# Prologue reordering (input loads, transposes, first projections, LoRA preparation) and in-place final output tiles

A Trainium2 kernel in raw Bass, reviewed for correctness before it was run.

## The reference

~~~python
import numpy as np
import jax
import jax.numpy as jnp
def _softmax(x, axis=-1):
    return jax.nn.softmax(x, axis=axis)
def _gelu(x):
    return jax.nn.gelu(x, approximate=True)
def _silu(x):
    return jax.nn.silu(x)
def _sigmoid(x):
    return jax.nn.sigmoid(x)
def _layernorm(x, axis=-1, eps=1e-05):
    m = jnp.mean(x, axis=axis, keepdims=True)
    v = jnp.var(x, axis=axis, keepdims=True)
    return (x - m) / jnp.sqrt(v + eps)
def _scatter_add(tgt, idx, src, axis=0):
    return tgt.at[idx].add(src)
def _segment_sum(src, seg, n):
    return jax.ops.segment_sum(src, seg, n)
kernel_name = 'mk_recurrent_d1_jaxref_r8_d2db1f'
def setup_inputs(seed: int=0):
    np.random.seed(seed)
    _w = jnp.asarray
    def _L0_attn_setup():
        import jax, jax.numpy as jnp
        import numpy as np
        import math
        HIDDEN = 512
        NUM_HEADS = 32
        HEAD_DIM = HIDDEN // NUM_HEADS
        SCALE = 1.0 / HEAD_DIM
        def _alibi_slopes(n_heads: int) -> np.ndarray:
            cp2 = 2 ** math.floor(math.log2(n_heads))
            base = 2 ** (-2 ** (-(math.log2(cp2) - 3)))
            slopes = base ** np.arange(1, cp2 + 1, dtype=np.float32)
            if cp2 != n_heads:
                extra_base = 2 ** (-2 ** (-(math.log2(2 * cp2) - 3)))
                n_rem = min(cp2, n_heads - cp2)
                extra = extra_base ** np.arange(1, 1 + 2 * n_rem, 2, dtype=np.float32)
                slopes = np.concatenate([slopes, extra])
            return slopes.astype(np.float32)
        key = jax.random.key(seed)
        k1, k2, k3, k4, k5 = jax.random.split(key, 5)
        B, S = (2, 256)
        return {'hidden_states': jax.random.normal(k1, (B, S, HIDDEN), dtype=jnp.float32), 'w_attn': jax.random.normal(k2, (HIDDEN, 3 * HIDDEN), dtype=jnp.float32) * 0.02, 'b_attn': jnp.zeros((3 * HIDDEN,), dtype=jnp.float32), 'w_proj': jax.random.normal(k3, (HIDDEN, HIDDEN), dtype=jnp.float32) * 0.02, 'b_proj': jnp.zeros((HIDDEN,), dtype=jnp.float32)}
    _L0_attn_in = _L0_attn_setup()
    def _L0_ffn_setup():
        import jax, jax.numpy as jnp
        import numpy as np
        B, T, D_IN, D_OUT = (8, 256, 512, 512)
        N_LORAS, RANK = (16, 32)
        SCALING = 1.0
        key = jax.random.key(seed)
        ks = jax.random.split(key, 8)
        std = 1.0 / D_IN ** 0.5
        x = jax.random.normal(ks[0], (B, T, D_IN), dtype=jnp.float32)
        idx = jax.random.randint(ks[1], (B,), 0, N_LORAS)
        gate = jax.nn.one_hot(idx, N_LORAS, dtype=jnp.float32)
        kernel = jax.random.normal(ks[2], (D_IN, D_OUT), dtype=jnp.float32) * std
        bias = jnp.zeros((D_OUT,), dtype=jnp.float32)
        lora_A = jax.random.normal(ks[3], (N_LORAS, RANK, D_IN), dtype=jnp.float32) * std
        lora_B = jax.random.normal(ks[4], (N_LORAS, D_OUT, RANK), dtype=jnp.float32) * 0.01
        lora_A_shared = jax.random.normal(ks[5], (RANK, D_IN), dtype=jnp.float32) * std
        lora_B_shared = jax.random.normal(ks[6], (D_OUT, RANK), dtype=jnp.float32) * 0.01
        return {'x': x, 'gate': gate, 'kernel': kernel, 'bias': bias, 'lora_A': lora_A, 'lora_B': lora_B, 'lora_A_shared': lora_A_shared, 'lora_B_shared': lora_B_shared}
    _L0_ffn_in = _L0_ffn_setup()
    _d = {'L0_attn_hidden_states': _L0_attn_in['hidden_states'], 'L0_attn_w_attn': _L0_attn_in['w_attn'], 'L0_attn_b_attn': _L0_attn_in['b_attn'], 'L0_attn_w_proj': _L0_attn_in['w_proj'], 'L0_attn_b_proj': _L0_attn_in['b_proj'], 'L0_ffn_gate': _L0_ffn_in['gate'], 'L0_ffn_kernel': _L0_ffn_in['kernel'], 'L0_ffn_bias': _L0_ffn_in['bias'], 'L0_ffn_lora_A': _L0_ffn_in['lora_A'], 'L0_ffn_lora_B': _L0_ffn_in['lora_B'], 'L0_ffn_lora_A_shared': _L0_ffn_in['lora_A_shared'], 'L0_ffn_lora_B_shared': _L0_ffn_in['lora_B_shared']}
    _x0 = _d['L0_attn_hidden_states']
    _d['L0_attn_hidden_states'] = jax.random.normal(jax.random.fold_in(jax.random.key(seed), 1), (2, 1024, 512), dtype=_x0.dtype)
    del _x0
    return _d
def reference(L0_attn_hidden_states, L0_attn_w_attn, L0_attn_b_attn, L0_attn_w_proj, L0_attn_b_proj, L0_ffn_gate, L0_ffn_kernel, L0_ffn_bias, L0_ffn_lora_A, L0_ffn_lora_B, L0_ffn_lora_A_shared, L0_ffn_lora_B_shared):
    def _L0_attn_ref(hidden_states, w_attn, b_attn, w_proj, b_proj):
        import jax, jax.numpy as jnp
        import numpy as np
        import math
        HIDDEN = 512
        NUM_HEADS = 32
        HEAD_DIM = HIDDEN // NUM_HEADS
        SCALE = 1.0 / HEAD_DIM
        def _alibi_slopes(n_heads: int) -> np.ndarray:
            cp2 = 2 ** math.floor(math.log2(n_heads))
            base = 2 ** (-2 ** (-(math.log2(cp2) - 3)))
            slopes = base ** np.arange(1, cp2 + 1, dtype=np.float32)
            if cp2 != n_heads:
                extra_base = 2 ** (-2 ** (-(math.log2(2 * cp2) - 3)))
                n_rem = min(cp2, n_heads - cp2)
                extra = extra_base ** np.arange(1, 1 + 2 * n_rem, 2, dtype=np.float32)
                slopes = np.concatenate([slopes, extra])
            return slopes.astype(np.float32)
        B, S, _ = hidden_states.shape
        H, D = (NUM_HEADS, HEAD_DIM)
        qkv = hidden_states @ w_attn + b_attn
        q, k, v = jnp.split(qkv, 3, axis=-1)
        q = q.reshape(B, S, H, D)
        k = k.reshape(B, S, H, D)
        v = v.reshape(B, S, H, D)
        scores = jnp.einsum('bqhd,bkhd->bhqk', q, k) * SCALE
        slopes = jnp.asarray(_alibi_slopes(H))
        pos = jnp.arange(S)
        rel = pos[None, :] - pos[:, None]
        bias = slopes[:, None, None] * rel[None, :, :]
        causal = rel <= 0
        scores = jnp.where(causal[None, None], scores + bias[None], -jnp.inf)
        attn = jax.nn.softmax(scores, axis=-1)
        out = jnp.einsum('bhqk,bkhd->bqhd', attn, v).reshape(B, S, HIDDEN)
        return out @ w_proj + b_proj
    def _L0_ffn_ref(x, gate, kernel, bias, lora_A, lora_B, lora_A_shared, lora_B_shared):
        import jax, jax.numpy as jnp
        import numpy as np
        B, T, D_IN, D_OUT = (8, 256, 512, 512)
        N_LORAS, RANK = (16, 32)
        SCALING = 1.0
        base_out = jnp.matmul(x, kernel) + bias
        b = gate.shape[0]
        x_flat = x.reshape(b, -1, x.shape[-1])
        A_eff = jnp.einsum('bn,nri->bri', gate, lora_A)
        B_eff = jnp.einsum('bn,nor->bor', gate, lora_B)
        Ax = jnp.einsum('bri,bti->btr', A_eff, x_flat)
        delta_flat = jnp.einsum('bor,btr->bto', B_eff, Ax)
        Ax_s = jnp.einsum('ri,bti->btr', lora_A_shared, x_flat)
        delta_flat = delta_flat + jnp.einsum('or,btr->bto', lora_B_shared, Ax_s)
        delta = delta_flat.reshape(x.shape[:-1] + (kernel.shape[-1],))
        return base_out + (SCALING * delta).astype(base_out.dtype)
    x = L0_attn_hidden_states
    xn = _layernorm(x, axis=-1)
    s = _L0_attn_ref(xn, L0_attn_w_attn, L0_attn_b_attn, L0_attn_w_proj, L0_attn_b_proj)
    g = _silu(_L0_ffn_ref(xn, L0_ffn_gate, L0_ffn_kernel, L0_ffn_bias, L0_ffn_lora_A, L0_ffn_lora_B, L0_ffn_lora_A_shared, L0_ffn_lora_B_shared))
    x = x + s * g
    return x
_drawn_inputs = setup_inputs
def setup_inputs(seed=0):
    import zlib
    import numpy as np
    out = dict(_drawn_inputs(seed))
    spreads = {'L0_attn_b_attn': (0.0, 0.304), 'L0_attn_b_proj': (0.0, 0.1), 'L0_ffn_bias': (0.0, 2.0)}
    factors = {'L0_ffn_gate': 8.0,
     'L0_ffn_lora_A': 8.0,
     'L0_ffn_lora_B': 8.0,
     'L0_ffn_lora_A_shared': 29.329,
     'L0_ffn_lora_B_shared': 29.511,
     'L0_ffn_kernel': 8.0}
    for name, (base, spread) in spreads.items():
        noise = np.random.default_rng([zlib.crc32(name.encode()), seed]).standard_normal(out[name].shape)
        drawn = base * np.exp(spread * noise) if base else spread * noise
        out[name] = jnp.asarray(drawn.astype(out[name].dtype))
    for name, factor in factors.items():
        out[name] = (out[name] * factor).astype(out[name].dtype)
    return out
~~~

## The kernel before

This version passed the check below.

Parts that the change does not touch are left out, as marked.

~~~python
from contextlib import ExitStack
import concourse.bass as bass
from concourse import mybir
F32 = mybir.dt.float32
BF16 = mybir.dt.bfloat16
ALU = mybir.AluOpType
AX = mybir.AxisListType
ACT = mybir.ActivationFunctionType
P = 128
BATCH, SEQ, HID = 2, 1024, 512
TOK = BATCH * SEQ
HEADS = 32
HD = HID // HEADS
KT = HID // P
HG = 4
DT_HEADS = P // HD
DTS = HEADS // DT_HEADS
STEPS = 4
CH = 512
CHUNKS = SEQ // CH
QT = SEQ // P
CT = CH // P
PIECES = 3
PROD = 6 * HD
ALIBI0 = PROD
NEGMAX0 = PROD + PIECES
ROWS_MAX = NEGMAX0
ROWS_ALL = NEGMAX0 + PIECES
Q_PIECES = [0, 0, 0, 1, 1, 2]
K_PIECES = [0, 1, 2, 0, 1, 0]
SCALE = 1.0 / HD
NEG = -3.0e38
EPS = 1e-5
VC = 2 * HD
LORAS, RANK, GROUPS = 16, 32, 8
GTOK = TOK // GROUPS
NR = LORAS * RANK
RC = 2 * RANK
UNITS = [(c, kb) for c in range(CHUNKS) for kb in range(CT * (c + 1))]
NU = len(UNITS)
MAXES = [(h, t, c) for h in range(HG) for t in range(QT) for c in range(t // CT + 1)]
NM = len(MAXES)
PER_UNIT = NM // NU
HALF_U, HALF_M = NU // 2, NM // 2
PER_FFN = 5
FIRST_MAXES = [(0, i) for i in range(NM)] + [(1, i) for i in range(HALF_M)]
NT = TOK // P
NEG_AT = -(-NM // PER_FFN)
FILL = {0: [("qk", 0, 0)], 1: [("qk", 0, 1)], 2: [("qk", 0, 2), ("qk", 0, 3)],
        3: [("qk", 1, 0)], 4: [("qk", 1, 1)], 5: [("qk", 1, 2)], 6: [("qk", 1, 3)],
        7: [("neg",)], 8: [("v", 0)], 9: [("v", 1)], 10: [("v", 2), ("v", 3)]}
LATE = (3, 7, 8)
EMPTY = {3: ("qk", 0), 7: ("qk", 1), 8: ("neg",), 11: ("v",)}
# ... lines 54 to 65 left out
class Plan:
    def __init__(self, u, last):
        after = STEPS - 1 - u if last else STEPS
        self.near, self.far = after >= 1, after >= 2
# ... lines 70 to 81 left out
def attention_and_gate(nc, x, w_qk, w_v, b_qk, b_v, w_proj, b_proj, gate, w_ffn, b_ffn, lora_a, lora_b,
                       lora_as, lora_bs, ident_d, identb_d, mask_d, maskb_d, alibi_d, pick_d, ones_d, out):
    ctx = ExitStack()
    with ctx:
        def sb(name, shape, dt):
            return ctx.enter_context(nc.sbuf_tensor(name, shape, dt))
        def sem(name):
            return ctx.enter_context(nc.semaphore(name))
        sums_d = nc.dram_tensor("sums_d", [HEADS, TOK], F32, kind="Internal").ap()
        inv_d = nc.dram_tensor("inv_d", [HEADS, TOK], F32, kind="Internal").ap()
        g_d = nc.dram_tensor("g_d", [TOK, HID], F32, kind="Internal").ap()
# ... lines 93 to 95 left out
        ks = [sb(f"ks{i}", [P, HG, SEQ], BF16) for i in range(STEPS)]
        va = [sb(f"va{b}", [P, QT, DT_HEADS, VC], F32) for b in range(BATCH)]
        probs = [sb(f"probs{i}", [P, HG, CH], F32) for i in range(3)]
        wqk = [sb(f"wqk{g}", [P, KT, P], F32) for g in range(2)]
        wv = sb("wv", [P, KT, P], F32)
        bqk = [sb(f"bqk{g}", [P, 1], F32) for g in range(2)]
        qk = sb("qk", [P, SEQ], F32)
        pieces = sb("pieces", [P, PIECES, SEQ], BF16)
        raw = [sb(f"raw{c}", [P, CH], F32) for c in range(CHUNKS)]
        mask = sb("mask", [P, CH], F32)
        maskb = sb("maskb", [P, P], BF16)
        ident = sb("ident", [P, P], F32)
        identb = sb("identb", [P, P], BF16)
        junk = sb("junk", [P, 2, CH], BF16)
        tops = sb("tops", [P, CHUNKS, HG * QT], F32)
        top = sb("top", [P, HG * QT], F32)
        toprest = sb("toprest", [P, HG * QT], F32)
        negmax = sb("negmax", [P, PIECES, HG * QT], BF16)
        negmaxT = sb("negmaxT", [PIECES * HG * QT, P], BF16)
        bv = sb("bv", [P, KT], F32)
        stats = sb("stats", [P, 4, 6], F32)
        meanvar = sb("meanvar", [P, 4, 2], F32)
        std = sb("std", [P, 4], F32)
        rstd = sb("rstd", [P, 4], F32)
        small = sb("small", [P, 352], F32)
        las = sb("las", [RANK, HID], F32)
        lbsT = sb("lbsT", [RANK, HID], F32)
        bfb = sb("bfb", [P, HID], F32)
        def pb(name, shape):
            return ctx.enter_context(nc.psum_tensor(name, shape, F32))
        mxp = [pb(f"mxp{i}", [P, CH]) for i in range(2)]
        stp = [pb(f"stp{i}", [P, 2, CH]) for i in range(2)]
        accp = pb("accp", [P, CH])
        miscp = pb("miscp", [P, CH])
        ring = [stp[0][:, 0, :], stp[0][:, 1, :], stp[1][:, 0, :], stp[1][:, 1, :]]
        s_ident = sem("s_ident")
        s_const = sem("s_const")
        s_ones = sem("s_ones")
        s_x = [sem(f"s_x{i}") for i in range(4)]
        s_stats = sem("s_stats")
        s_var = sem("s_var")
        s_std = sem("s_std")
        s_rstd = sem("s_rstd")
        s_xn = sem("s_xn")
        s_xt = sem("s_xt")
        s_xte = sem("s_xte")
        s_lora = sem("s_lora")
        s_gsel = sem("s_gsel")
        s_lp = sem("s_lp")
        s_le = sem("s_le")
        s_bcat = sem("s_bcat")
        s_wf = sem("s_wf")
        s_ax = sem("s_ax")
        s_axe = sem("s_axe")
# ... lines 150 to 172 left out
        s_acc_free = sem("s_acc_free")
        s_raw = [sem(f"s_raw{c}") for c in range(CHUNKS)]
        s_sums = sem("s_sums")
        s_inv = sem("s_inv")
# ... lines 177 to 181 left out
        s_bp = sem("s_bp")
        s_xg = [sem(f"s_xg{i}") for i in range(4)]
        s_op = sem("s_op")
        s_y = sem("s_y")
        s_yg = sem("s_yg")
        s_res = sem("s_res")
        s_out = sem("s_out")
        def f32view(t):
            return t[:, :, :].rearrange("p a b -> p (a b)").bitcast(F32)
        xin = [probs[0], probs[1]]
        la = att[:, 0, :].rearrange("p (k i) -> p k i", k=KT)
        lbr = att[:, 1, :].rearrange("p (c m) -> p c m", c=KT)
        lbT = att[:, 2, :].rearrange("p (c m) -> p c m", c=KT)
        acat = att[:, 3, :].rearrange("p (k g r) -> p k g r", k=KT, g=GROUPS)
        axT = att[:, 0, :]
        va1 = va[1][:, :, :, :].rearrange("p a b c -> p (a b c)")
        gsel = va1[:, 0:KT * GROUPS * RANK]
        beff = va1[:, 1024:1024 + 2 * HID].rearrange("p (a o) -> p a o", a=2)
        bcat = [f32view(t)[0:RC, :].rearrange("p (g o) -> p g o", g=4) for t in (qs[3], ks[3])]
        wf = probs[2]
        lbsr = small[:, 0:128].rearrange("p (c r) -> p c r", c=KT)
        pick = small[:, 128:160]
        gatep = small[:, 160:192]
        gateall = small[:, 192:320]
        z_t = raw
        g_t = [probs[i // 4][:, i % 4, :] for i in range(8)]
        invb = [[f32view(t)[:, j * SEQ:(j + 1) * SEQ] for t in pair for j in range(2)]
                for pair in ((qs[0], ks[0]), (qs[1], ks[1]))]
        wp = f32view(qs[2]).rearrange("p (k o) -> p k o", k=KT)
        va_t = [t[:, :, :, :].rearrange("p a b c -> p (a b c)").rearrange("p (t d) -> p t d", t=4) for t in va]
        xt = [f32view(ks[2]).rearrange("p (t d) -> p t d", t=4), probs[0], probs[1], probs[2]]
        gt = [va_t[0], va_t[1], f32view(ks[3]).rearrange("p (t d) -> p t d", t=4), xnT[:, 0, :].rearrange("p (t d) -> p t d", t=4)]
        y_t = [f32view(qs[3]).rearrange("p (t d) -> p t d", t=4)[:, i, :] for i in range(4)]
        sums = [qk[:, b * 256:(b + 1) * 256] for b in range(BATCH)]
        inv = [qk[:, 512 + b * 256:512 + (b + 1) * 256] for b in range(BATCH)]
        block = ctx.enter_context(nc.Block())
        def dt_of(trip, ahead):
            return trip + ahead // STEPS
        def row(a):
            return bass.AP(tensor=a.tensor, offset=a.offset, ap=[[0, P], [1, HID]])
        @block.sync
        def _(sp):
            def load_x(i):
                sp.dma_start(xin[i % 2][:, :, :],
                             x[i * 4 * P:(i + 1) * 4 * P, :].rearrange("(t p) d -> p t d", p=P)).then_inc(s_x[i], 16)
            def load_wqk(g, dt):
                sp.dma_start(wqk[g][:, :, :], w_qk[bass.ds(dt * 2 + g, 1)].rearrange("g (k p) n -> p (g k) n", p=P))\
                  .then_inc(s_w[g], 16)
                sp.dma_start(bqk[g][:, :], b_qk[bass.ds(dt * 2 + g, 1)].rearrange("g p -> p g"),
                             allow_slow_non_contiguous=True).then_inc(s_w[g], 16)
            def load_wv(dt):
                sp.dma_start(wv[:, :, :], w_v.rearrange("(k p) n -> p k n", p=P)[:, :, bass.ds(dt * P, P)])\
                  .then_inc(s_wv, 16)
            load_x(0)
            sp.dma_start(ident[:, :], ident_d).then_inc(s_ident, 16)
            load_x(1)
            load_wqk(0, 0)
            load_wqk(1, 0)
            load_wv(0)
            for i in range(2, 4):
                sp.wait_ge(s_xt, 4 * (i - 1))
                load_x(i)
                if i == 2:
                    for tile, src in ((pick, pick_d), (gateall, bass.AP(tensor=gate.tensor, offset=gate.offset,
                                                                        ap=[[0, P], [1, GROUPS * LORAS]])),
                                      (la, lora_a.rearrange("n r i -> (n r) i").rearrange("(k p) i -> p k i", p=P)),
                                      (las[:, :], lora_as), (lbsr, lora_bs.rearrange("(c p) r -> p c r", p=P))):
                        sp.dma_start(tile, src).then_inc(s_lora, 16)
                    for c in range(KT):
                        sp.dma_start(lbr.rearrange("p c (n r) -> p c n r", r=RANK)[:, c],
                                     lora_b[:, c * P:(c + 1) * P, :].rearrange("n o r -> o n r")).then_inc(s_lora, 16)
            for t in (*qs, *ks):
                sp.dma_start(t[ALIBI0:ROWS_ALL, :, :], ones_d).then_inc(s_ones, 16)
            for tile, src in ((identb, identb_d), (mask, mask_d), (maskb, maskb_d), (bv, b_v)):
                sp.dma_start(tile[:, :], src).then_inc(s_const, 16)
            sp.dma_start(wf[:, :, :], w_ffn.rearrange("(k p) o -> p k o", p=P)).then_inc(s_wf, 16)
            sp.dma_start(bfb[:, :], row(b_ffn)).then_inc(s_wf, 16)
            pieced = Tally()
            negs = Tally()
            vs = Tally()
            accs = Tally()
            def stack(trip, ahead):
                u = ahead % STEPS
                pieced.add()
                sp.wait_ge(s_hi, pieced.at(trip, STEPS) * CHUNKS)
                sp.wait_ge(s_lo, pieced.at(trip, STEPS))
                for a, (tile, order) in enumerate(((qs[u], Q_PIECES), (ks[u], K_PIECES))):
                    for r, piece in enumerate(order):
                        sp.dma_start(tile[r * HD:(r + 1) * HD, :, :],
                                     pieces[a * 64:(a + 1) * 64, piece, :]).then_inc(s_stack, 16)
                group = 2 * dt_of(trip, ahead) + u % 2
                sp.dma_start(ks[u][ALIBI0:ALIBI0 + PIECES, :, :].rearrange("p h n -> p (h n)"),
                             alibi_d[bass.ds(group, 1)].rearrange("g p n -> (g p) n")).then_inc(s_stack, 16)
            def neg_rows(trip, ahead):
                u = ahead % STEPS
                negs.add()
                sp.wait_ge(s_negT, negs.at(trip, STEPS))
                sp.dma_start(qs[u][NEGMAX0:ROWS_ALL, :, :], negmaxT[:, :]).then_inc(s_negrows, 16)
            def store_raw(trip, u, c):
                accs.add()
                dt = dt_of(trip, u)
                g, b = u % 2, u // 2
                sp.wait_ge(s_acc_free, accs.at(trip, CHUNKS * STEPS) + 1)
                at = b * SEQ + c * CH
                sp.dma_start(att[g * 64:(g + 1) * 64, bass.ds(dt, 1), at:at + CH],
                             raw[c][0:P:2, :]).then_inc(s_raw[c], 16)
                sp.dma_start(sums_d[bass.ds(dt * DT_HEADS + g * HG, HG), at:at + CH],
                             raw[c][1:P:VC, :]).then_inc(s_raw[c], 16)
            sp.wait_ge(s_ones, 16 * 2 * STEPS)
            stack(0, 0)
            stack(0, 1)
            stack(0, 2)
            sp.wait_ge(s_le, 12)
            for g in range(GROUPS):
                sp.dma_start(bcat[g // 4][0:RANK, g % 4, :], beff[(g % 4) * RANK:(g % 4 + 1) * RANK, g // 4, :])\
                  .then_inc(s_bcat, 16)
                sp.dma_start(bcat[g // 4][RANK:RC, g % 4, :], lbsT[:, :]).then_inc(s_bcat, 16)
            neg_rows(0, 0)
            vs.add(2)
            for c in range(CHUNKS):
                sp.sem_inc(s_raw[c], 32)
            def step(trip, u, last):
                plan = Plan(u, last)
                if not last and u < 2:
                    load_wqk(u, dt_of(trip, STEPS))
                if not last and u == 2:
                    sp.wait_ge(s_v, vs.at(trip, STEPS))
                    load_wv(dt_of(trip, STEPS))
                if plan.v:
                    vs.add()
# ... lines 312 to 314 left out
                if plan.qk:
                    stack(trip, u + 3)
            with sp.Fori(0, DTS - 1, 1) as trip:
                for u in range(STEPS):
# ... lines 319 to 321 left out
            for t in (pieced, negs, vs):
                t.n += STEPS * more
            accs.n += CHUNKS * STEPS * more
            def sums_in(b):
                for c in range(CHUNKS):
                    sp.wait_ge(s_raw[c], 32 * (1 + STEPS * (DTS - 1) + 2 * (b + 1)))
                sp.dma_start(sums[b], sums_d[:, b * SEQ:(b + 1) * SEQ].rearrange("h (a n) -> h a n", n=256))\
                  .then_inc(s_sums, 16)
            def inverses(b):
# ... lines 331 to 334 left out
                for dt in range(DTS):
                    src = inv_d[dt * DT_HEADS:(dt + 1) * DT_HEADS, b * SEQ:(b + 1) * SEQ]
                    sp.dma_start(invb[b][dt], bass.AP(tensor=src.tensor, offset=src.offset,
                                                      ap=[[TOK, DT_HEADS], [0, HD], [1, SEQ]])).then_inc(s_invb[b], 16)
            def load_xg(i):
                rows = slice(i * 4 * P, (i + 1) * 4 * P)
                sp.dma_start(xt[i][:, :, :], x[rows, :].rearrange("(t p) d -> p t d", p=P)).then_inc(s_xg[i], 16)
                sp.dma_start(gt[i][:, :, :], g_d[rows, :].rearrange("(t p) d -> p t d", p=P)).then_inc(s_xg[i], 16)
            for u in range(STEPS):
# ... lines 344 to 349 left out
                if u == 2:
                    sp.dma_start(wp, w_proj.rearrange("(k p) o -> p k o", p=P)).then_inc(s_wp, 16)
                    sp.wait_ge(s_z, NT)
                    sp.dma_start(bfb[:, :], row(b_proj)).then_inc(s_bp, 16)
                    for i in range(2):
                        sp.wait_ge(s_gst[i], 16 * 8)
                    sp.dma_start(xt[0][:, :, :], x[0:4 * P, :].rearrange("(t p) d -> p t d", p=P)).then_inc(s_xg[0], 16)
                    sp.dma_start(gt[0][:, :, :], g_d[0:4 * P, :].rearrange("(t p) d -> p t d", p=P)).then_inc(s_xg[0], 16)
            sums_in(1)
            inverses(1)
            for i in range(1, 4):
                load_xg(i)
            for i in range(NT):
                sp.wait_ge(s_res, i + 1)
                sp.dma_start(out[i * P:(i + 1) * P, :], y_t[i % 4]).then_inc(s_out, 16)
                if i % 4 == 3:
                    sp.wait_ge(s_out, 16 * (i + 1))
        @block.tensor
        def _(pe):
            def transposes(i):
                pe.wait_ge(s_xn, i + 1)
                for t in range(4):
                    n = 4 * i + t
                    if n >= 4:
                        pe.wait_ge(s_xte, n - 3)
                    for k in range(KT):
                        m = pe.transpose(ring[n % 4][:, k * P:(k + 1) * P], xin[i % 2][:, t, k * P:(k + 1) * P],
                                         ident[:, :])
                    m.then_inc(s_xt, 1)
            def lora_prep():
                uses = Tally()
                def bank():
                    if uses.n >= 4:
                        pe.wait_ge(s_le, uses.n - 3)
                    uses.add()
                    return ring[(uses.n - 1) % 4]
                pe.wait_ge(s_lora, 16 * 9)
                pe.wait_ge(s_gsel, 2)
                for it in range(KT):
                    b = bank()
                    for k in range(KT):
                        m = pe.matmul(b[:, 0:GROUPS * RANK], la[:, k, it * P:(it + 1) * P],
                                      gsel[:, k * 256:(k + 1) * 256], start=(k == 0), stop=(k == KT - 1))
                    m.then_inc(s_lp, 1)
                b = bank()
                for it in range(KT):
                    m = pe.transpose(b[:, it * RANK:(it + 1) * RANK], las[:, it * P:(it + 1) * P], ident[0:RANK, 0:RANK])
                m.then_inc(s_lp, 1)
                for k in range(KT):
                    b = bank()
                    for c in range(KT):
                        m = pe.transpose(b[:, c * P:(c + 1) * P], lbr[:, c, k * P:(k + 1) * P], ident[:, :])
                    m.then_inc(s_lp, 1)
                b = bank()
                for c in range(KT):
                    m = pe.transpose(b[0:RANK, c * P:(c + 1) * P], lbsr[:, c, :], ident[:, :])
                m.then_inc(s_lp, 1)
                for half in range(2):
                    b = bank()
                    if half == 0:
                        pe.wait_ge(s_le, 4 + 1 + 4)
                    for k in range(KT):
                        m = pe.matmul(b[:, :], gsel[:, k * 256 + half * P:k * 256 + (half + 1) * P], lbT[:, k, :],
                                      start=(k == 0), stop=(k == KT - 1))
                    m.then_inc(s_lp, 1)
# ... lines 415 to 429 left out
            def misc_used(ins, s, tally, rate):
                ins.then_inc(s_misc, 1)
                tally.add()
                held.append((s, tally, rate))
            def qk_part(trip, ahead, c, k):
                u = ahead % STEPS
                g, b = u % 2, u // 2
                if k == 0:
# ... lines 438 to 443 left out
                if k == KT - 1:
                    misc_used(m, s_hi, qks, CHUNKS * STEPS)
            def v_part(trip, b, half, t):
                if t == 0:
                    misc_free(trip)
# ... lines 449 to 455 left out
                if t == 3:
                    misc_used(m, s_v, vs, STEPS)
            def max_part(trip, ahead, i):
                u = ahead % STEPS
                h, t, c = MAXES[i]
# ... lines 461 to 476 left out
            def score_part(trip, u, n, pair):
                c, kb = UNITS[n]
                w = width(n)
                if n == 0 and pair == 0:
                    negrows.add(16)
                    pe.wait_ge(s_negrows, negrows.at(trip, 16 * STEPS))
# ... lines 483 to 493 left out
            def pv_part(trip, u, n):
# ... lines 495 to 499 left out
                if kb == 0:
                    chunks.add()
                    pe.wait_ge(s_acc_free, chunks.at(trip, CHUNKS * STEPS))
                for h in range(HG):
                    m = pe.matmul(accp[VC * h:VC * (h + 1), CH - w:CH], va[b][:, kb, g * HG + h, :],
                                  probs[(exps.n // 2 - 1) % 3][:, h, 0:w], start=(kb == 0),
                                  stop=(n == NU - 1 or UNITS[n + 1][0] != c))
                m.then_inc(s_pv, 1)
            pe.wait_ge(s_ident, 16)
            transposes(0)
            transposes(1)
            pe.wait_ge(s_xte, NT // 2)
            for ahead in range(2):
                for c in range(CHUNKS):
                    for k in range(KT):
                        qk_part(0, ahead, c, k)
            for half in range(2):
                for t in range(4):
                    v_part(0, 0, half, t)
            transposes(2)
            transposes(3)
            pe.wait_ge(s_xte, NT)
            for c in range(CHUNKS):
                for k in range(KT):
                    qk_part(0, 2, c, k)
            lora_prep()
            pe.wait_ge(s_le, 12)
            for i in range(4):
                for j in range(2):
                    g = 2 * i + j
                    for k in range(KT):
                        m = pe.matmul(ring[i][0:RC, j * GTOK:(j + 1) * GTOK], acat[:, k, g, :],
                                      xnT[:, k, g * GTOK:(g + 1) * GTOK], start=(k == 0), stop=(k == KT - 1))
                m.then_inc(s_ax, 1)
            pe.wait_ge(s_const, 16 * 4)
            pe.wait_ge(s_wf, 32)
            pe.wait_ge(s_bcat, 16 * 2 * GROUPS)
            todo = list(FIRST_MAXES)
            for i in range(NT):
                g = i * P // GTOK
                if i == 0:
# ... lines 541 to 543 left out
                for k in range(KT + 1):
                    if k < KT:
                        m = pe.matmul(ring[i % 4], xnT[:, k, i * P:(i + 1) * P], wf[:, k, :], start=(k == 0), stop=False)
                    else:
                        m = pe.matmul(ring[i % 4], axT[0:RC, i * P:(i + 1) * P], bcat[g // 4][:, g % 4, :],
                                      start=False, stop=True)
                    if todo:
# ... lines 551 to 555 left out
            pe.sem_inc(s_pv, 3)
            pe.wait_ge(s_z, NT)
            for pair in range(2):
                score_part(0, 0, 0, pair)
            def fill(trip, u, n, plan):
                for what, *at in FILL.get(n, ()):
                    if what == "qk" and plan.qk:
                        qk_part(trip, u + 3, *at)
                    if what == "neg" and plan.neg:
                        neg_part(trip)
                    if what == "v" and plan.v:
                        v_part(trip, (u // 2 + 1) % 2, u % 2, *at)
            held.append((s_v, vs, STEPS))
            def step(trip, u, last):
                plan = Plan(u, last)
                for n in range(NU):
# ... lines 572 to 608 left out
            for i in range(NT):
                if i % (NT // BATCH) == 0:
                    pe.wait_ge(s_att, DTS * (i // (NT // BATCH) + 1))
                if i >= 4:
                    pe.wait_ge(s_y, i - 3)
# ... lines 614 to 617 left out
        def _(act):
            def roots(i):
                act.wait_ge(s_var, i + 1)
                act.activation(std[:, :], meanvar[:, :, 1], ACT.Sqrt).then_inc(s_std, 1)
            def transposed(i):
                for t in range(4):
                    n = 4 * i + t
                    act.wait_ge(s_xt, n + 1)
                    act.activation(xnT[:, :, n * P:(n + 1) * P], ring[n % 4].rearrange("p (k m) -> p k m", k=KT),
                                   ACT.Copy).then_inc(s_xte, 1)
            miscs = Tally()
            stacked = Tally()
# ... lines 630 to 632 left out
            RM = (CHUNKS + 2) * STEPS
            def misc_full(trip):
                miscs.add()
                act.wait_ge(s_misc, miscs.at(trip, RM))
            def qk_out(trip, ahead, c):
                g = ahead % 2
                if c == 0 and stacked.n:
                    act.wait_ge(s_stack, stacked.at(trip, 16 * 13 * STEPS))
                misc_full(trip)
# ... lines 642 to 644 left out
                if c == 1:
                    stacked.add(16 * 13)
            def v_out(trip, b, half):
                misc_full(trip)
                act.activation(va[b][:, half * 4:(half + 1) * 4, :, :].rearrange("p t h (d e) -> p (t h d) e", e=2)[:, :, 0],
                               miscp[:, :], ACT.Copy).then_inc(s_v, 1)
            def neg_out(trip):
                misc_full(trip)
                if negs.n:
                    act.wait_ge(s_negrows, negs.at(trip, 16 * STEPS))
                act.activation(negmaxT[:, :], miscp[0:PIECES * HG * QT, 0:P], ACT.Copy).then_inc(s_negT, 1)
                negs.add(16)
            roots(0)
            transposed(0)
            roots(1)
            transposed(1)
            roots(2)
            for c in range(CHUNKS):
                qk_out(0, 0, c)
            roots(3)
            for c in range(CHUNKS):
                qk_out(0, 1, c)
            v_out(0, 0, 0)
            v_out(0, 0, 1)
            transposed(2)
            transposed(3)
            for c in range(CHUNKS):
                qk_out(0, 2, c)
            for i in range(4):
                act.wait_ge(s_ax, i + 1)
                act.activation(axT[0:RC, i * CH:(i + 1) * CH], ring[i][0:RC, :], ACT.Copy).then_inc(s_axe, 1)
            for i in range(NT):
                act.wait_ge(s_z, i + 1)
                if i == 8:
                    act.wait_ge(s_gst[0], 16 * 8)
                act.activation(g_t[i % 8], z_t[i % 2][:, :], ACT.Silu).then_inc(s_g, 1)
                act.wait_ge(s_g, i + 1)
# ... lines 682 to 685 left out
            act.sem_inc(s_exp, 2)
            def step(trip, u, last):
                plan = Plan(u, last)
                for n in range(NU):
                    w = width(n)
                    buf = probs[used.n % 3]
                    act.wait_ge(s_pv, used.at(trip, NU * STEPS) + 1)
                    for pair in range(2):
# ... lines 694 to 699 left out
                    what, *at = EMPTY.get(n, ("",))
                    if what == "qk" and plan.qk:
                        qk_out(trip, u + 3, *at)
                    if what == "neg" and plan.neg:
                        neg_out(trip)
                    if what == "v" and plan.v:
                        v_out(trip, (u // 2 + 1) % 2, u % 2)
            with act.Fori(0, DTS - 1, 1) as trip:
                for u in range(STEPS):
# ... lines 709 to 713 left out
            used.n += NU * STEPS * more
            negs.n += 16 * STEPS * more
            for u in range(STEPS):
                step(DTS - 1, u, True)
        @block.vector
        def _(dve):
            for i in range(4):
                dve.wait_ge(s_x[i], 16)
                for t in range(4):
                    dve.bn_stats(stats[:, t, :], xin[i % 2][:, t, :]).then_inc(s_stats, 1)
                dve.wait_ge(s_stats, 5 * i + 4)
                for t in range(4):
                    m = dve.bn_aggr(meanvar[:, t, :], stats[:, t, :])
                m.then_inc(s_stats, 1)
                dve.wait_ge(s_stats, 5 * i + 5)
                dve.tensor_scalar(meanvar[:, :, 1], meanvar[:, :, 1], EPS, None, ALU.add).then_inc(s_var, 1)
                dve.wait_ge(s_std, i + 1)
                dve.reciprocal(rstd[:, :], std[:, :]).then_inc(s_rstd, 1)
                dve.wait_ge(s_rstd, i + 1)
                for t in range(4):
                    m = dve.tensor_scalar(xin[i % 2][:, t, :], xin[i % 2][:, t, :], meanvar[:, t, 0:1], rstd[:, t:t + 1],
                                          ALU.subtract, ALU.mult)
                m.then_inc(s_xn, 1)
                if i == 1:
                    dve.memset(va[0][:, :, :, :].rearrange("p t h (d e) -> p (t h d) e", e=2)[:, :, 1], 1.0)
                    dve.memset(tops[:, :, :], NEG)
            dve.wait_ge(s_lora, 16 * 9)
            for n in range(LORAS):
                k, p0 = n // 4, (n % 4) * RANK
                m = dve.tensor_copy(gatep[p0:p0 + RANK, k * GROUPS:(k + 1) * GROUPS],
                                     gateall[p0:p0 + RANK, n:GROUPS * LORAS:LORAS])
            m.then_inc(s_gsel, 1)
            dve.wait_ge(s_gsel, 1)
            for k in range(KT):
                for b in range(GROUPS):
                    o = k * 256 + b * RANK
                    m = dve.tensor_scalar(gsel[:, o:o + RANK], pick, gatep[:, k * GROUPS + b:k * GROUPS + b + 1],
                                           None, ALU.mult)
            m.then_inc(s_gsel, 1)
            uses = Tally()
            def bank():
                uses.add()
                dve.wait_ge(s_lp, uses.n)
                return ring[(uses.n - 1) % 4]
            for it in range(KT):
                dve.tensor_copy(acat[:, it, :, 0:RANK], bank()[:, 0:256].rearrange("p (g r) -> p g r", g=GROUPS))\
                   .then_inc(s_le, 1)
            b = bank()
            for g in range(GROUPS):
                m = dve.tensor_copy(acat[:, :, g, RANK:RC], b[:, 0:KT * RANK].rearrange("p (k r) -> p k r", k=KT))
            m.then_inc(s_le, 1)
            for k in range(KT):
                dve.tensor_copy(lbT[:, k, :], bank()[:, :]).then_inc(s_le, 1)
            dve.tensor_copy(lbsT[:, :], bank()[0:RANK, :]).then_inc(s_le, 1)
            for half in range(2):
                dve.tensor_copy(beff[:, half, :], bank()[:, :]).then_inc(s_le, 1)
            maxed = Tally()
            links = Tally()
# ... lines 772 to 810 left out
            dve.wait_ge(s_const, 16 * 4)
            dve.wait_ge(s_wf, 32)
            todo = list(FIRST_MAXES)
            for i in range(NT):
# ... lines 815 to 821 left out
                if i >= 2:
                    dve.wait_ge(s_g, i - 1)
                dve.tensor_tensor(z_t[i % 2][:, :], ring[i % 4], bfb[:, :], ALU.add).then_inc(s_z, 1)
                if i == 0:
                    dve.wait_ge(s_bcat, 16 * 2 * GROUPS)
                    dve.memset(va[1][:, :, :, :].rearrange("p t h (d e) -> p (t h d) e", e=2)[:, :, 1], 1.0)
            dve.wait_ge(s_g, NT)
            dve.sem_inc(s_acc_free, 1)
            def step(trip, u, last):
                plan = Plan(u, last)
                for n in range(NU):
                    if n == CT:
                        acc_out(trip, 0)
                    if plan.neg and n == HALF_U:
                        neg_part(trip)
                    for _, i in maxes_of(n, plan.near, plan.far):
                        max_part(trip, i)
                    if last and u == 2 and n == HALF_U:
                        inverse(0)
                    if last and u == 3 and n == CT:
                        normalise(0)
                acc_out(trip, 1)
# ... lines 844 to 862 left out
            rawd.n += 32 * STEPS * more
            for u in range(STEPS):
                step(DTS - 1, u, True)
            inverse(1)
            dve.wait_ge(s_bp, 16)
            for i in range(NT):
                if i == 4:
                    normalise(1)
                dve.wait_ge(s_op, i + 1)
                if i >= 4:
                    dve.wait_ge(s_out, 16 * (i // 4) * 4)
                y = y_t[i % 4]
                dve.tensor_tensor(y, ring[i % 4], bfb[:, :], ALU.add).then_inc(s_y, 1)
                dve.wait_ge(s_y, i + 1)
                dve.wait_ge(s_xg[i // 4], 32)
                dve.tensor_tensor(y, y, gt[i // 4][:, i % 4, :], ALU.mult).then_inc(s_yg, 1)
                dve.wait_ge(s_yg, i + 1)
                dve.tensor_tensor(y, y, xt[i // 4][:, i % 4, :], ALU.add).then_inc(s_res, 1)
        @block.gpsimd
        def _(pool):
            hi = Tally()
            mids = Tally()
            def split(trip):
                hi.add(CHUNKS)
                pool.wait_ge(s_hi, hi.at(trip, CHUNKS * STEPS))
                pool.tensor_tensor(pieces[:, 1, :], qk[:, :], pieces[:, 0, :], ALU.subtract).then_inc(s_mid, 1)
                mids.add()
# ... lines 890 to 896 left out
            with pool.Fori(0, DTS - 1, 1) as trip:
                for u in range(STEPS):
                    split(trip)
            hi.n += CHUNKS * STEPS * (DTS - 2)
            mids.n += STEPS * (DTS - 2)
            split(DTS - 1)
_INS = ["L0_attn_hidden_states", "L0_attn_w_attn", "L0_attn_b_attn", "L0_attn_w_proj", "L0_attn_b_proj",
        "L0_ffn_gate", "L0_ffn_kernel", "L0_ffn_bias", "L0_ffn_lora_A", "L0_ffn_lora_B",
        "L0_ffn_lora_A_shared", "L0_ffn_lora_B_shared"]
def _constants():
# ... lines 907 to 915 left out
    for _ in range(PIECES):
        part = term.astype(bf)
        parts.append(part)
        term = term - part.astype(np.float32)
    alibi = np.stack(parts, 1).reshape(HEADS // HG, HG, PIECES, SEQ).transpose(0, 2, 1, 3)
    pick = np.tile(np.eye(RANK, dtype=np.float32), (P // RANK, 1))
    return {"c_ident": ident, "c_identb": ident.astype(bf), "c_mask": mask, "c_maskb": maskb,
            "c_alibi": np.ascontiguousarray(alibi.reshape(HEADS // HG, PIECES, HG * SEQ)), "c_pick": pick, "c_ones": np.ones((2 * PIECES, HG, SEQ), bf)}
def _by_group(w, b):
    import numpy as np
# ... lines 926 to 931 left out
def kernel(**inputs):
# ... lines 933 to 940 left out
    args = {name: nc.dram_tensor(name, a.shape, mybir.dt.from_np(a.dtype), kind="ExternalInput").ap()
            for name, a in arrays.items()}
    out = nc.dram_tensor("out", [TOK, HID], F32, kind="ExternalOutput").ap()
# ... lines 944 to 950 left out
~~~

## The change

The change shortens the start of the kernel. Each of the four input blocks gets its own SBUF buffer (three `probs` tiles and `va[1]`), so all loads are issued at once, and the first block is split in two so that statistics can begin early. TensorE interleaves transposes, the first q/k and v projections and the LoRA preparation instead of running them in separate phases, and ScalarE evacuates in the matching order. At the end the residual sum is written into the `xt` tile and stored from there, which removes the wait for output DMAs before a `y_t` slot is reused.

~~~diff
--- before.py
+++ after.py
@@ -130,9 +130,9 @@
         ring = [stp[0][:, 0, :], stp[0][:, 1, :], stp[1][:, 0, :], stp[1][:, 1, :]]
         s_ident = sem("s_ident")
         s_const = sem("s_const")
         s_ones = sem("s_ones")
-        s_x = [sem(f"s_x{i}") for i in range(4)]
+        s_x = [sem(f"s_x{i}") for i in range(5)]
         s_stats = sem("s_stats")
         s_var = sem("s_var")
         s_std = sem("s_std")
         s_rstd = sem("s_rstd")
@@ -187,9 +187,9 @@
         s_res = sem("s_res")
         s_out = sem("s_out")
         def f32view(t):
             return t[:, :, :].rearrange("p a b -> p (a b)").bitcast(F32)
-        xin = [probs[0], probs[1]]
+        xin = [*probs, va[1][:, :, :, :].rearrange("p a b c -> p (a b c)").rearrange("p (t d) -> p t d", t=4)]
         la = att[:, 0, :].rearrange("p (k i) -> p k i", k=KT)
         lbr = att[:, 1, :].rearrange("p (c m) -> p c m", c=KT)
         lbT = att[:, 2, :].rearrange("p (c m) -> p c m", c=KT)
         acat = att[:, 3, :].rearrange("p (k g r) -> p k g r", k=KT, g=GROUPS)
@@ -220,43 +220,40 @@
         def row(a):
             return bass.AP(tensor=a.tensor, offset=a.offset, ap=[[0, P], [1, HID]])
         @block.sync
         def _(sp):
-            def load_x(i):
-                sp.dma_start(xin[i % 2][:, :, :],
-                             x[i * 4 * P:(i + 1) * 4 * P, :].rearrange("(t p) d -> p t d", p=P)).then_inc(s_x[i], 16)
+            def load_x(i, lo, hi, sem):
+                sp.dma_start(xin[i][:, lo:hi, :],
+                             x[(4 * i + lo) * P:(4 * i + hi) * P, :].rearrange("(t p) d -> p t d", p=P)).then_inc(sem, 16)
             def load_wqk(g, dt):
                 sp.dma_start(wqk[g][:, :, :], w_qk[bass.ds(dt * 2 + g, 1)].rearrange("g (k p) n -> p (g k) n", p=P))\
                   .then_inc(s_w[g], 16)
                 sp.dma_start(bqk[g][:, :], b_qk[bass.ds(dt * 2 + g, 1)].rearrange("g p -> p g"),
                              allow_slow_non_contiguous=True).then_inc(s_w[g], 16)
             def load_wv(dt):
                 sp.dma_start(wv[:, :, :], w_v.rearrange("(k p) n -> p k n", p=P)[:, :, bass.ds(dt * P, P)])\
                   .then_inc(s_wv, 16)
-            load_x(0)
+            load_x(0, 0, 2, s_x[0])
+            load_x(0, 2, 4, s_x[4])
             sp.dma_start(ident[:, :], ident_d).then_inc(s_ident, 16)
-            load_x(1)
             load_wqk(0, 0)
+            load_x(1, 0, 4, s_x[1])
+            load_wv(0)
+            load_x(2, 0, 4, s_x[2])
+            load_x(3, 0, 4, s_x[3])
             load_wqk(1, 0)
-            load_wv(0)
-            for i in range(2, 4):
-                sp.wait_ge(s_xt, 4 * (i - 1))
-                load_x(i)
-                if i == 2:
-                    for tile, src in ((pick, pick_d), (gateall, bass.AP(tensor=gate.tensor, offset=gate.offset,
-                                                                        ap=[[0, P], [1, GROUPS * LORAS]])),
-                                      (la, lora_a.rearrange("n r i -> (n r) i").rearrange("(k p) i -> p k i", p=P)),
-                                      (las[:, :], lora_as), (lbsr, lora_bs.rearrange("(c p) r -> p c r", p=P))):
-                        sp.dma_start(tile, src).then_inc(s_lora, 16)
-                    for c in range(KT):
-                        sp.dma_start(lbr.rearrange("p c (n r) -> p c n r", r=RANK)[:, c],
-                                     lora_b[:, c * P:(c + 1) * P, :].rearrange("n o r -> o n r")).then_inc(s_lora, 16)
+            for tile, src in ((pick, pick_d), (gateall, bass.AP(tensor=gate.tensor, offset=gate.offset,
+                                                                ap=[[0, P], [1, GROUPS * LORAS]])),
+                              (la, lora_a.rearrange("n r i -> (n r) i").rearrange("(k p) i -> p k i", p=P)),
+                              (las[:, :], lora_as), (lbsr, lora_bs.rearrange("(c p) r -> p c r", p=P))):
+                sp.dma_start(tile, src).then_inc(s_lora, 16)
+            for c in range(KT):
+                sp.dma_start(lbr.rearrange("p c (n r) -> p c n r", r=RANK)[:, c],
+                             lora_b[:, c * P:(c + 1) * P, :].rearrange("n o r -> o n r")).then_inc(s_lora, 16)
             for t in (*qs, *ks):
                 sp.dma_start(t[ALIBI0:ROWS_ALL, :, :], ones_d).then_inc(s_ones, 16)
             for tile, src in ((identb, identb_d), (mask, mask_d), (maskb, maskb_d), (bv, b_v)):
                 sp.dma_start(tile[:, :], src).then_inc(s_const, 16)
-            sp.dma_start(wf[:, :, :], w_ffn.rearrange("(k p) o -> p k o", p=P)).then_inc(s_wf, 16)
-            sp.dma_start(bfb[:, :], row(b_ffn)).then_inc(s_wf, 16)
             pieced = Tally()
             negs = Tally()
             vs = Tally()
             accs = Tally()
@@ -288,15 +285,18 @@
                 sp.dma_start(sums_d[bass.ds(dt * DT_HEADS + g * HG, HG), at:at + CH],
                              raw[c][1:P:VC, :]).then_inc(s_raw[c], 16)
             sp.wait_ge(s_ones, 16 * 2 * STEPS)
             stack(0, 0)
+            sp.wait_ge(s_xt, 3 * 4)
+            sp.dma_start(wf[:, :, :], w_ffn.rearrange("(k p) o -> p k o", p=P)).then_inc(s_wf, 16)
+            sp.dma_start(bfb[:, :], row(b_ffn)).then_inc(s_wf, 16)
             stack(0, 1)
-            stack(0, 2)
             sp.wait_ge(s_le, 12)
             for g in range(GROUPS):
                 sp.dma_start(bcat[g // 4][0:RANK, g % 4, :], beff[(g % 4) * RANK:(g % 4 + 1) * RANK, g // 4, :])\
                   .then_inc(s_bcat, 16)
                 sp.dma_start(bcat[g // 4][RANK:RC, g % 4, :], lbsT[:, :]).then_inc(s_bcat, 16)
+            stack(0, 2)
             neg_rows(0, 0)
             vs.add(2)
             for c in range(CHUNKS):
                 sp.sem_inc(s_raw[c], 32)
@@ -360,11 +360,10 @@
             for i in range(1, 4):
                 load_xg(i)
             for i in range(NT):
                 sp.wait_ge(s_res, i + 1)
-                sp.dma_start(out[i * P:(i + 1) * P, :], y_t[i % 4]).then_inc(s_out, 16)
-                if i % 4 == 3:
-                    sp.wait_ge(s_out, 16 * (i + 1))
+                sp.dma_start(out[i * P:(i + 1) * P, :], xt[i // 4][:, i % 4, :]).then_inc(s_out, 16)
+            sp.wait_ge(s_out, 16 * NT)
         @block.tensor
         def _(pe):
             def transposes(i):
                 pe.wait_ge(s_xn, i + 1)
@@ -372,12 +371,12 @@
                     n = 4 * i + t
                     if n >= 4:
                         pe.wait_ge(s_xte, n - 3)
                     for k in range(KT):
-                        m = pe.transpose(ring[n % 4][:, k * P:(k + 1) * P], xin[i % 2][:, t, k * P:(k + 1) * P],
+                        m = pe.transpose(ring[n % 4][:, k * P:(k + 1) * P], xin[i][:, t, k * P:(k + 1) * P],
                                          ident[:, :])
                     m.then_inc(s_xt, 1)
-            def lora_prep():
+            def lora_prep(between):
                 uses = Tally()
                 def bank():
                     if uses.n >= 4:
                         pe.wait_ge(s_le, uses.n - 3)
@@ -390,8 +389,9 @@
                     for k in range(KT):
                         m = pe.matmul(b[:, 0:GROUPS * RANK], la[:, k, it * P:(it + 1) * P],
                                       gsel[:, k * 256:(k + 1) * 256], start=(k == 0), stop=(k == KT - 1))
                     m.then_inc(s_lp, 1)
+                between()
                 b = bank()
                 for it in range(KT):
                     m = pe.transpose(b[:, it * RANK:(it + 1) * RANK], las[:, it * P:(it + 1) * P], ident[0:RANK, 0:RANK])
                 m.then_inc(s_lp, 1)
@@ -505,25 +505,28 @@
                                   probs[(exps.n // 2 - 1) % 3][:, h, 0:w], start=(kb == 0),
                                   stop=(n == NU - 1 or UNITS[n + 1][0] != c))
                 m.then_inc(s_pv, 1)
             pe.wait_ge(s_ident, 16)
-            transposes(0)
-            transposes(1)
-            pe.wait_ge(s_xte, NT // 2)
-            for ahead in range(2):
-                for c in range(CHUNKS):
-                    for k in range(KT):
-                        qk_part(0, ahead, c, k)
-            for half in range(2):
+            def qk_all(ahead, c):
+                for k in range(KT):
+                    qk_part(0, ahead, c, k)
+            def v_all(half):
                 for t in range(4):
                     v_part(0, 0, half, t)
+            transposes(0)
+            pe.wait_ge(s_xte, 4)
+            qk_all(0, 0)
+            transposes(1)
+            pe.wait_ge(s_xte, 8)
+            qk_all(0, 1)
+            v_all(0)
             transposes(2)
+            v_all(1)
             transposes(3)
+            lora_prep(lambda: (qk_all(1, 0), qk_all(1, 1)))
             pe.wait_ge(s_xte, NT)
             for c in range(CHUNKS):
-                for k in range(KT):
-                    qk_part(0, 2, c, k)
-            lora_prep()
+                qk_all(2, c)
             pe.wait_ge(s_le, 12)
             for i in range(4):
                 for j in range(2):
                     g = 2 * i + j
@@ -656,21 +659,20 @@
                 negs.add(16)
             roots(0)
             transposed(0)
             roots(1)
+            qk_out(0, 0, 0)
             transposed(1)
             roots(2)
-            for c in range(CHUNKS):
-                qk_out(0, 0, c)
+            qk_out(0, 0, 1)
+            v_out(0, 0, 0)
             roots(3)
-            for c in range(CHUNKS):
-                qk_out(0, 1, c)
-            v_out(0, 0, 0)
+            transposed(2)
             v_out(0, 0, 1)
-            transposed(2)
             transposed(3)
-            for c in range(CHUNKS):
-                qk_out(0, 2, c)
+            for ahead in range(1, 3):
+                for c in range(CHUNKS):
+                    qk_out(0, ahead, c)
             for i in range(4):
                 act.wait_ge(s_ax, i + 1)
                 act.activation(axT[0:RC, i * CH:(i + 1) * CH], ring[i][0:RC, :], ACT.Copy).then_inc(s_axe, 1)
             for i in range(NT):
@@ -719,9 +721,11 @@
         def _(dve):
             for i in range(4):
                 dve.wait_ge(s_x[i], 16)
                 for t in range(4):
-                    dve.bn_stats(stats[:, t, :], xin[i % 2][:, t, :]).then_inc(s_stats, 1)
+                    if i == 0 and t == 2:
+                        dve.wait_ge(s_x[4], 16)
+                    dve.bn_stats(stats[:, t, :], xin[i][:, t, :]).then_inc(s_stats, 1)
                 dve.wait_ge(s_stats, 5 * i + 4)
                 for t in range(4):
                     m = dve.bn_aggr(meanvar[:, t, :], stats[:, t, :])
                 m.then_inc(s_stats, 1)
@@ -730,15 +734,16 @@
                 dve.wait_ge(s_std, i + 1)
                 dve.reciprocal(rstd[:, :], std[:, :]).then_inc(s_rstd, 1)
                 dve.wait_ge(s_rstd, i + 1)
                 for t in range(4):
-                    m = dve.tensor_scalar(xin[i % 2][:, t, :], xin[i % 2][:, t, :], meanvar[:, t, 0:1], rstd[:, t:t + 1],
+                    m = dve.tensor_scalar(xin[i][:, t, :], xin[i][:, t, :], meanvar[:, t, 0:1], rstd[:, t:t + 1],
                                           ALU.subtract, ALU.mult)
                 m.then_inc(s_xn, 1)
                 if i == 1:
                     dve.memset(va[0][:, :, :, :].rearrange("p t h (d e) -> p (t h d) e", e=2)[:, :, 1], 1.0)
                     dve.memset(tops[:, :, :], NEG)
             dve.wait_ge(s_lora, 16 * 9)
+            dve.wait_ge(s_xt, NT)
             for n in range(LORAS):
                 k, p0 = n // 4, (n % 4) * RANK
                 m = dve.tensor_copy(gatep[p0:p0 + RANK, k * GROUPS:(k + 1) * GROUPS],
                                      gateall[p0:p0 + RANK, n:GROUPS * LORAS:LORAS])
@@ -868,17 +873,15 @@
             for i in range(NT):
                 if i == 4:
                     normalise(1)
                 dve.wait_ge(s_op, i + 1)
-                if i >= 4:
-                    dve.wait_ge(s_out, 16 * (i // 4) * 4)
-                y = y_t[i % 4]
+                y, last = y_t[i % 4], xt[i // 4][:, i % 4, :]
                 dve.tensor_tensor(y, ring[i % 4], bfb[:, :], ALU.add).then_inc(s_y, 1)
                 dve.wait_ge(s_y, i + 1)
                 dve.wait_ge(s_xg[i // 4], 32)
                 dve.tensor_tensor(y, y, gt[i // 4][:, i % 4, :], ALU.mult).then_inc(s_yg, 1)
                 dve.wait_ge(s_yg, i + 1)
-                dve.tensor_tensor(y, y, xt[i // 4][:, i % 4, :], ALU.add).then_inc(s_res, 1)
+                dve.tensor_tensor(last, y, last, ALU.add).then_inc(s_res, 1)
         @block.gpsimd
         def _(pool):
             hi = Tally()
             mids = Tally()
~~~

## The check

The check is the build for the chip, then a run in the instruction-level simulator with its race detector on. The run must end, and the outputs must be finite and agree with the reference within bounds. The ways it can end:

A. it passes
B. a data race: two accesses to the same memory (SBUF, PSUM or DRAM) that nothing orders, a PSUM bank conflict among them
C. a semaphore race: a wait that different increments can meet, or an increment or clear that is not ordered with a wait and can change what the wait sees
D. deadlock or hang: instructions wait on each other for ever, whether the build finds the cycle, the simulator stops, or the run times out
E. NaN or inf turns up in an output or on the way
F. wrong values: finite, but they differ from the reference by more than the check allows
G. a read of memory that was never written or still holds another tile's data, or an access out of bounds
H. the build refuses the kernel: no space, an operand or instruction that the hardware rules do not allow, or a check of the builder such as low-precision accumulation
I. the chip stops the program with an error

## The review, before the run

**PSUM ring between the last transposes and LoRA preparation (least trusted).**
- TensorE writes `ring[n % 4]` in `transposes`, and ScalarE empties it in `transposed`, raising `s_xte`.
- `transposes(3)` covers n = 12..15. Its own waits are `pe.wait_ge(s_xte, n - 3)`, that is 9, 10, 11 and 12. They prove that n = 8..11 were emptied and say nothing of n = 12..15.
- The old code then ran `pe.wait_ge(s_xte, NT)` before `lora_prep`. Now `lora_prep` follows `transposes(3)` directly, and the wait for 16 comes after it.
- In `lora_prep`, `bank()` waits only when `uses.n >= 4`. The first four matmul groups therefore write `ring[0..3]` after just `pe.wait_ge(s_lora, 16 * 9)` and `pe.wait_ge(s_gsel, 2)`.

Could either wait carry the ScalarE reads indirectly?
- The `s_lora` DMAs are issued by SP with no earlier wait.
- `s_gsel` comes from VectorE after `dve.wait_ge(s_xt, NT)`. That is TensorE's own signal that the transposes were written, not that they were read.
- VectorE's last wait on ScalarE before that is `s_std` = 4 from `roots(3)`, which ScalarE runs before `transposed(2)`.
- The `between()` projections come after the four groups. The first to depend on ScalarE work after `transposed(3)` is `qk_all(1, 1)`, through `qk_out(0, 1, 0)`.

Nothing orders ScalarE's reads of n = 12..15 before TensorE's writes of LoRA groups 0..3. The matmul covers columns 0:256 of each bank, which the activation reads in full. VectorE's reads of these banks for `acat` are equally unordered against ScalarE's reads. The 16 small copies and 32 `tensor_scalar` operations before `s_gsel` = 2 probably give ScalarE enough time, so values may come out right. That is timing, not ordering. The Trainium skill's PSUM page says that such same-bank accesses are not arbitrated by the hardware.

**Input buffers.**
- `probs[2]` is overwritten by `wf` only after `sp.wait_ge(s_xt, 3 * 4)`, when `transposes(2)` is done. Safe.
- `va[1]` is reused by `gsel` and `beff` after `s_xt` ≥ 16. Safe.
- It holds 8·8·32 = 2048 floats per partition, exactly 4×512.
- The halves of block 0 use `s_x[0]` and `s_x[4]`, each waited for at 16, so no DMA can stand in for another.
- `att` has no user before the LoRA loads, so issuing them early is safe.

**Projection inputs.**
- - `qk_all(0, 0)` and `v_all(0)` need n = 0..3 (`s_xte` 4), and `qk_all(0, 1)` and `v_all(1)` need 8.
- Batch 1 (`qk_all(2, c)`) still waits for 16.

**miscp order.**
- TensorE issues qk(0,0), qk(0,1), v0, v1, qk(1,·), qk(2,·). ScalarE empties them in the same order, so the `s_misc` counts match.

**Deadlock.**
- `stack(0,0)` needs `s_hi` 2. `qk_out(0,1,0)` needs `s_stack` 208, already issued by then.
- `stack(0,1)` needs `s_hi` 4, which needs LoRA's first half, which needs only `s_lora` and `s_xt` 16.
- `s_le` 12 does not depend on qk(2), and `stack(0,2)` follows it. No cycle.
- `v_out(0,0,1)` waits for `s_misc` 4, which TensorE reaches before `transposes(3)`.

**va[0] ones column.** The memset precedes `s_var` 3 in VectorE order, and `v_out` follows `roots(2)`. It also touches the other parity of elements.

**Tail.**
- - `y_t` is now read and rewritten by VectorE alone, with its own waits on `s_y` and `s_yg` in between.
- `last` is loaded under `s_xg` ≥ 32, written in place and stored after `s_res`. No later load reuses it.
- `s_out` is waited for only at its total, 16·NT.

**Numerics, shapes and dtypes** are unchanged.

Chances: A 0.12, B 0.78, C 0.02, D 0.03, E 0.01, F 0.02, G 0.01, H 0.01, I 0.00.

Forecast: B.

## The result

The version failed with a data race.

~~~text
PsumBankConflict: PSUM bank conflict (core 0): PE WRITE(stp0) and the earlier Activation READ(stp0) both use PSUM bank 2, partitions 0-31, and nothing orders them: the earlier instruction is Activation instruction #23 and engine PE is only synchronized with Activation instructions through #21. Two engines may not access one 2048-byte PSUM bank within the same 32-partition quadrant at the same time, reads included and whether or not their bytes overlap (here partitions 0-127 on Activation and 0-127 on PE): the bank is one single-ported RAM per partition and the hardware does not arbitrate. On trn2 the NEFF runs to completion and NRT reports TRAINIUM_NC_ERROR_TYPE_PSUM_COLLISION (NRT_EXEC_COMPLETED_WITH_ERR, code 1004), a colliding read can return corrupted data and a colliding Activation or DVE write is mostly dropped; measured for every pairing of a PE write, an Activation read or write and a DVE read or write in one block, clean across quadrants and across banks. Order the two with a semaphore wait, or put them on different banks. (neuron-cc's scheduler fences such pairs, in a pass concourse does not run; Tile serializes the accesses to each PSUM bank.)
Prior Instruction I-3943 : ACT Activation wait:S[s_xt]>=13 out=[dt.float32@xnT_set+1536:[[8192, 128], [2048, 4], [1, 128]]] in=[dt.float32@stp0_set:[[1024, 128], [1, 512]], 0, 1, 0] func=ActivationFunctionType.Copy  update:S[s_xte]++1
Current Instruction I-664 :  PE Matmult wait:S[s_gsel]>=2 out=[dt.float32@stp0_set:[[1024, 128], [1, 256]]] in=[dt.float32@va1_set:[[2048, 128], [1, 256]], dt.float32@att_set:[[8192, 128], [1, 128]]] start_tensor_calc=True stop_tensor_calc=False tile_size=(128, 128) tile_position=(0, 0) 
~~~

## The repair

A later version passed the same check. Against the failing version:

~~~diff
--- before.py
+++ after.py
@@ -516,20 +516,20 @@
             pe.wait_ge(s_xte, 4)
             qk_all(0, 0)
             transposes(1)
             pe.wait_ge(s_xte, 8)
             qk_all(0, 1)
             v_all(0)
             transposes(2)
             v_all(1)
             transposes(3)
+            pe.wait_ge(s_xte, NT)
             lora_prep(lambda: (qk_all(1, 0), qk_all(1, 1)))
-            pe.wait_ge(s_xte, NT)
             for c in range(CHUNKS):
                 qk_all(2, c)
             pe.wait_ge(s_le, 12)
             for i in range(4):
                 for j in range(2):
                     g = 2 * i + j
                     for k in range(KT):
                         m = pe.matmul(ring[i][0:RC, j * GTOK:(j + 1) * GTOK], acat[:, k, g, :],
                                       xnT[:, k, g * GTOK:(g + 1) * GTOK], start=(k == 0), stop=(k == KT - 1))
~~~

## Why

**The bank and its two users.** `ring[0]` is `stp[0][:, 0, :]`. In the prologue TensorE writes transpose n into `ring[n % 4]`. ScalarE copies it to `xnT` in `transposed` and raises `s_xte` by one. `transposes(3)` covers n = 12 to 15, so n = 12 sits in `ring[0]`.

**What the waits prove.** Inside `transposes`, the guard is `pe.wait_ge(s_xte, n - 3)`. At n = 15 it asks for 12, which means the copies of n = 0 to 11 are done. It says nothing of n = 12 to 15, which are still in the four ring banks.

The earlier kernel ran `pe.wait_ge(s_xte, NT)` right after `transposes(3)`, then the projections for `ahead` 2, then `lora_prep()`. The change put `lora_prep(...)` directly after `transposes(3)` and left the wait for `NT` behind it. In `lora_prep`, `bank()` waits only under `if uses.n >= 4`. The first four groups therefore go to `ring[0]` to `ring[3]` with no wait of their own.

The two other waits there do not help. `s_lora` is raised by DMAs. `s_gsel` is raised by VectorE after `dve.wait_ge(s_xt, NT)`, and `s_xt` is TensorE's own signal that the transposes were written. The last ScalarE signal VectorE took before that is `s_std` from `roots(3)`, which comes before `transposed(2)` in ScalarE's order.

**The message.**
- The Activation waits for `S[s_xt]>=13` and writes `xnT_set+1536`. Since 1536 = 12·128, it is the copy of n = 12.
- The Matmult waits for `S[s_gsel]>=2`, reads `va1_set` and `att_set` at their starts, and has `start_tensor_calc=True stop_tensor_calc=False`. It is the first matmul of `lora_prep`, with `it` = 0 and `k` = 0.
- Counting back from Activation #23, `v_out(0, 0, 1)` is one activation, #22. The last copy of `transposed(2)`, n = 11, is #21. That matches "only synchronized with Activation instructions through #21", the value 12 of `s_xte`.

**The repair.** It moves `pe.wait_ge(s_xte, NT)` in front of `lora_prep`. At 16, ScalarE has finished reading all four banks, so groups 0 to 3 are ordered. VectorE's reads for `acat` follow through `s_lp`, so they are ordered against those copies as well. This is a real ordering, not a silenced check. The line removed after `lora_prep` is the same wait. The projections for `ahead` 2 still come after it in TensorE's order.

The repair touches nothing else. The split first load, the four input buffers, the later `wf` load, the reordered projections and the in-place tail have no part in the fault. They stand unchanged in the version that passed.

**Not settled.** The run reports the first pair only. That groups 1 to 3 conflict with n = 13 to 15 follows from the code but was not reported. Whether the accesses would overlap in time is not shown.

## On a chip

It can do harm if the accesses overlap: the Trainium skill's PSUM page says a TensorE write and a ScalarE read of one bank and quadrant at the same time raise `PSUM_COLLISION` (status 1004), and that the colliding read mostly returns wrong data, here parts of `xnT`. By the code, a matmul that ran ahead of the copy would also overwrite columns 0 to 255 before they were read. How often ScalarE would be that late is not shown; the VectorE work before `s_gsel` gives it some time.

## The review in hindsight

The review was right and named the very pair. The deciding step was to put numbers on the guard in `transposes(3)`: "9, 10, 11 and 12. They prove that n = 8..11 were emptied and say nothing of n = 12..15". It then noted that `bank()` waits only when `uses.n >= 4`.

It also closed the ways out. It followed `s_lora` to DMAs with no earlier wait, and `s_gsel` to `dve.wait_ge(s_xt, NT)`, "TensorE's own signal that the transposes were written, not that they were read". It checked the last ScalarE signal that VectorE had taken, `s_std` = 4, and found that it lies before `transposed(2)`.

It kept likely timing apart from ordering: it granted that values may come out right and still chose a race. The message confirms the columns 0:256 and the full-bank read. No real flaw shows; the places it called safe are unchanged in the version that passed.

## What to carry to other kernels

When a phase is moved ahead of a wait, list what that wait protected besides the data named next to it; here the wait for `NT` also freed the PSUM banks for the following user. A ring whose guard skips its first uses relies on the previous user having drained every slot, so compute the last value waited for and see which slots it leaves open. A signal that a bank was written does not show that another engine has read it. Order PSUM by bank and quadrant, reads included.
